# A change to a kernel

A Trainium2 kernel in raw Bass. Each change is traced through the code before it is run; then its result is given, and at the end why.

## The inputs

From the reference program:

~~~python
kernel_name = 'mk_xattn_ffn_d2_seqx_r4_0787e5'
~~~

The reference program's inputs, by name, type and shape:

~~~text
x: float32 [2, 1024, 256]
ctx_1024: float32 [2, 77, 256]
L0_xattn_Wq: float32 [256, 16, 64]
L0_xattn_Wk: float32 [256, 16, 64]
L0_xattn_Wv: float32 [256, 16, 64]
L0_xattn_scale_q: float32 [64]
L0_xattn_scale_k: float32 [64]
L0_xattn_Wo: float32 [16, 64, 256]
L0_xattn_bo: float32 [256]
L0_ffn_router_w: float32 [256, 8]
L0_ffn_w_in: float32 [8, 256, 256]
L0_ffn_b_in: float32 [8, 256]
L0_ffn_w_out: float32 [8, 256, 256]
L0_ffn_b_out: float32 [8, 256]
L1_xattn_W: float32 [256, 512]
L1_xattn_b: float32 [256]
L1_ffn_router_w: float32 [8, 256]
L1_ffn_router_b: float32 [8]
L1_ffn_w1: float32 [8, 1024, 256]
L1_ffn_b1: float32 [8, 1024]
L1_ffn_w2: float32 [8, 256, 1024]
L1_ffn_b2: float32 [8, 256]
~~~

## The kernel

This version passes the check below. Parts that the changes do not touch are left out, as marked.

~~~python
import math
from contextlib import ExitStack
import concourse.bass as bass
from concourse import mybir
F32, F16, I32, U32 = mybir.dt.float32, mybir.dt.float16, mybir.dt.int32, mybir.dt.uint32
ALU = mybir.AluOpType
ACT = mybir.ActivationFunctionType
AX = mybir.AxisListType
P = 128
RSQRT_SEED = 0x5F3759DF
def product(shape):
    r = 1
# ... lines 13 to 25 left out
class LayerNorm:
    def __init__(self, n, sem, region, at, ps, D, tiles):
        self.n, self.ps = n, ps
        self.full32, at = carve(region, at, [2, D], F32)
        self.rows, at = carve(region, at, [2, 2 * D], F16)
        self.xT, at = carve(region, at, [2, 2 * D // P, P], F16)
# ... lines 32 to 35 left out
        self.before = n // 2 * tiles
# ... lines 37 to 43 left out
def slots_of_tiles(rows, experts, tiles):
    return (rows + experts * (tiles * P - 1)) // (tiles * P)
def build(nc, x, ctx_t, wq, wk, wv, scale_q, scale_k, wo, bo, rw0, w_in0, b_in0, w_out0, b_out0,
          cw1_t, cw2_t, cb, rw1_t, rb1, w1_t, b1, w2_t, b2, out):
    T, D = x.shape
    DC = D // P
    NT = T // P
    NB = 2
    L = ctx_t.shape[1] // NB
    DH = scale_q.shape[0]
    HE = wq.shape[1]
    NH = HE // DH
    NP = NH // 2
    PW = 2 * L
    NS = NH * L
    KC = math.ceil(NS / P)
    E = rw0.shape[1]
# ... lines 61 to 64 left out
    LAG = 2
# ... lines 66 to 68 left out
    CH = 1024
# ... lines 70 to 73 left out
    VW_STEPS = NB * math.ceil(L * NH / P) // VW_STEP
    with ExitStack() as ctx:
# ... lines 76 to 78 left out
        def sem(name):
            if name not in sems:
                sems[name] = ctx.enter_context(nc.semaphore(name))
            return sems[name]
        W1R = sb("w1_region", [P, 16384], F32)
        W2R = sb("w2_region", [P, 16384], F32)
        WBR = sb("wb_region", [P, 8192], F32)
        X = sb("x_res", [P, NT, D], F32)
        SLR = sb("slot_region", [P, 4096], F32)
        STG = sb("staging", [P, 2, CH], F32)
        w1s, _ = carve(W1R, 0, [E * 2 * DC * H1], F16)
        w2s, _ = carve(W2R, 0, [E * 2 * (H1 // P) * D], F16)
        wb_in, at = carve(WBR, 0, [E * 2 * DC * H0], F16)
        wb_out, at = carve(WBR, at, [E * 2 * (H0 // P) * D], F16)
# ... lines 93 to 96 left out
        zt, at = carve(W1R, 0, [NP, NB, 2 * P + PW], F32)
        pb2, at = carve(W1R, at, [KC * P], F32)
        at += 4 * D * 4
        onehot0, _ = carve(W1R, 32768, [NT, P, 2], F16)
        ln0 = LayerNorm(0, sem, W1R, at, half(0, 0), D, NT)
        ln1 = LayerNorm(1, sem, W1R, ln0.end, half(0, 1), D, NT)
        ctx_s, at = carve(W1R, ln1.end, [DC, NB * L], F32)
        cw2, at = carve(W1R, at, [DC, D], F32)
        cmb, at = carve(W1R, at, [DC, NB, P], F32)
        cmean, at = carve(W1R, at, [DC, NB], F32)
        cb_s, at = carve(W1R, at, [NB, D], F32)
        route0, _ = carve(W1R, ln1.end, [1700], F32)
        assert at <= 65536
        wk_s, at = carve(WBR, 0, [DC, HE], F32)
        wv_s, at = carve(WBR, at, [DC, HE], F32)
        wo_s, at = carve(WBR, at, [NP, D], F32)
        assert at <= 32768
        wq_h, at = carve(W2R, 0, [DC, HE], F16)
        wq_l, at = carve(W2R, at, [DC, HE], F16)
        kbh, at = carve(W2R, at, [NP, NB, 2, L], F16)
        kbl, at = carve(W2R, at, [NP, NB, 2, L], F16)
        vw, at = carve(W2R, at, [NB, KC, 2, D], F16)
        qsq, at = carve(W2R, at, [NP, P], F32)
        pb01, at = carve(W2R, at, [2, KC * P], F32)
        qh, at = carve(W2R, at, [NP, P], F16)
        ql, at = carve(W2R, at, [NP, P], F16)
        k_heads, at = carve(W2R, at, [3, NB * L], F32)
        rs, at = carve(W2R, at, [2, NH], F32)
        pt, _ = carve(SLR, 0, [2, 2, KC, P], F16)
        bo_row, at = carve(W2R, at, [D], F32)
        ident_f, at = carve(W2R, at, [P], F32)
        head_sum, at = carve(W2R, at, [NP, NH], F32)
        x_st6, at = carve(W2R, at, [NT, 6], F32)
        x_mv, at = carve(W2R, at, [NT, 2], F32)
        x_rv, at = carve(W2R, at, [NT, 2], F32)
        assert at <= 65536
        pb = [pb01[:, 0, :], pb01[:, 1, :], pb2]
        kf = pb[0][:, 0:NP * NB * L].rearrange("p (j c) -> p j c", j=NP)
        ksq = pb[1][:, 0:NP * NB * L].rearrange("p (j c) -> p j c", j=NP)
        head_spread = pb2[0:NH, 0:NP * P].rearrange("h (j f) -> h j f", j=NP)
        ident_h = sb("ident_h", [P, P], F16)
        before = sb("before", [P, P], F16)
# ... lines 139 to 145 left out
        ctx_bias = sb("ctx_bias", [P, NB, 2, D], F16)
# ... lines 147 to 162 left out
        gates = sb("gates", [P, 2, NT], F32)
# ... lines 164 to 178 left out
        PRE = len(chunks)
# ... lines 180 to 188 left out
        for store, src in ((w1s, w1_t), (w2s, w2_t)):
            v = store.rearrange("p (e s n) -> p e s n", s=2, n=per)
            for e in range(E):
                for part in range(per // CH):
                    c = slice(part * CH, (part + 1) * CH)
# ... lines 194 to 196 left out
        own = A_CH - (B_CH - PRE)
# ... lines 198 to 202 left out
        WITH_SLOTS = range(PRE + A_CH, NCH - LATE)
# ... lines 204 to 207 left out
        spare, _ = carve(W2R, (E - 2) * 2 * CH * 4, [2, CH], F32)
        RINGED = range(PRE + A_CH + 2, NCH - LATE - 2)
# ... lines 210 to 226 left out
        for layer, (H, wa, wb, b_s) in enumerate(((H0, wb_in, wb_out, b_in0_s), (H1, w1s, w2s, b1_s))):
# ... lines 228 to 234 left out
            m.rows, at = carve(SLR, at, [m.RING, m.A, (2 * D, ROW1)[layer]], F16)
            m.y, at = carve(SLR, at, [m.YB, m.A, D], F32)
            if layer == 0:
# ... lines 238 to 242 left out
                m.b2, _ = carve(W2R, 65536 - 8192, [E * D], F32)
            else:
# ... lines 245 to 248 left out
                m.b2, _ = carve(WBR, 24576, [E * D], F32)
            moes.append(m)
        w_slot = STG[:, :, :].rearrange("p a b -> p (a b)").bitcast(F16).rearrange("p (s n) -> p s n", n=H1)
        NG_BUF = 3
        yg, at = carve(WBR, 0, [NG_BUF, 2, D], F32)
        ln2 = LayerNorm(2, sem, WBR, at, half(0, 0), D, NT)
        ln3 = LayerNorm(3, sem, WBR, ln2.end, half(1, 0), D, NT)
        onehot1, at = carve(SLR, 0, [NT, P, 2], F16)
        route1, at = carve(SLR, at, [1700], F32)
        second, at = carve(SLR, at, [NQS[1]], F32)
        slot_gates, at = carve(SLR, at, [NQS[1]], F32)
        assert ln3.end <= 24576 and at <= 16384
        token_gates = gates[:, :, :].rearrange("p c t -> p (c t)").rearrange("p (t c) -> p t c", c=2)
# ... lines 262 to 287 left out
        kq_ps = bank[0][0:NH, 0:NB * L]
# ... lines 289 to 299 left out
        LAST = slice(FULL * 6, NH)
# ... lines 301 to 332 left out
        def _(sp):
# ... lines 334 to 360 left out
            def turn_norm(o, i):
# ... lines 362 to 364 left out
                sp.dma_start(o.xT[:, i % 2], o.rows[:, i % 2, :], transpose=True).then_inc(norm_turned(o, i)[0], 16)
# ... lines 366 to 369 left out
            load(X[:, 0:q4, :], xv[:, 0:q4, :], "x_loaded0")
# ... lines 371 to 374 left out
            for h in range(2):
                load(sks[h * DH:(h + 1) * DH, 0:1], scale_q.rearrange("(e o) -> e o", o=1), "scales_loaded")
                load(sks[h * DH:(h + 1) * DH, 1:2], scale_k.rearrange("(e o) -> e o", o=1), "scales_loaded")
# ... lines 378 to 381 left out
            for b in range(NB):
                load(cb_s[:, b, :], cb.partition_broadcast(P), "cb_loaded")
            for g in range(1, 4):
                load(X[:, g * q4:(g + 1) * q4, :], xv[:, g * q4:(g + 1) * q4, :], f"x_loaded{g}")
# ... lines 386 to 393 left out
            sp.wait_ge(sem("vw_done"), NB * KC)
            rows_v = [r.rearrange("(t p) d -> t p d", p=P) for r in rows_dram]
            def keep_rows(o, i):
                sp.wait_ge(o.lo, i + 1)
                kept = rows_v[0][i] if o.n == 1 else rows_v[1][i, :, 0:D].bitcast(F16)
                sp.dma_start(kept, o.rows[:, i % 2, :]).then_inc(sem(f"rows_kept{o.n}_{i % 2}"), 16)
            stage(PRE)
            stage(PRE + 1)
            turn_norm(ln0, 5)
            for i in range(NT):
# ... lines 404 to 408 left out
                stage(PRE + 2 + i)
# ... lines 410 to 436 left out
            for t in (slice(0, NT // 2), slice(NT // 2, NT)):
                sp.dma_start(ov[:, t, :], X[:, t, :]).then_inc(sem("residual_out"), 16)
# ... lines 439 to 442 left out
            for j in range(AT_ONCE, m.NSLOT):
# ... lines 444 to 446 left out
                sp.dma_start(m.xT[:, j % m.XB, :, :], m.rows[:, j % m.RING, 0, 0:2 * D],
# ... lines 448 to 450 left out
        def _(pool):
# ... lines 452 to 461 left out
            link(g.memset(flat[0:DH, 0:NP * NH:NH + 2], 1.0))
            g.memset(flat[DH:P, 1:NP * NH:NH + 2], 1.0).then_inc(sem("heads_ready"), 1)
# ... lines 464 to 467 left out
            link(g.affine_select(out=spread, in_=spread, compare_op=ALU.is_ge, fill=0.0, base=0,
                                 pattern=[[1, NP * P]], channel_multiplier=-DH))
            g.affine_select(out=spread, in_=spread, compare_op=ALU.is_ge, fill=0.0, base=DH - 1,
                            pattern=[[-1, NP * P]], channel_multiplier=DH).then_inc(sem("spread_ready"), 1)
            def x_rstd(g4):
                pool.wait_ge(sem("x_variances"), g4 + 1)
                n = slice(g4 * NT // 4, (g4 + 1) * NT // 4)
                link(g.tensor_tensor(x_rv[:, n, 0], x_mv[:, n, 1], neghalf[:, 0:1].to_broadcast([P, NT // 4]), ALU.pow))
                link(g.tensor_tensor(x_rv[:, n, 1], x_mv[:, n, 0], x_rv[:, n, 0], ALU.mult))
                g.tensor_scalar(x_rv[:, n, 1], x_rv[:, n, 1], -1.0, None, ALU.mult).then_inc(sem("x_rstd"), 1)
# ... lines 478 to 502 left out
            g.iota(iota_r[:, :, :], pattern=[[1, P], [0, 2]], base=0, channel_multiplier=0,
                   allow_small_or_imprecise_dtypes=True).then_inc(sem("consts_ready"), 1)
            def split_lo(k):
                pool.wait_ge(sem("chunk_scaled"), scaled(k))
                g.tensor_tensor(chunks[k][2], staged(k), chunks[k][1], ALU.subtract).then_inc(sem(f"chunk_lo{k % 2}"), 1)
            def rstd(o, i):
# ... lines 509 to 513 left out
                g.tensor_scalar(r[:, 1:2], mv[:, o.n, i % 2, 0:1], r[:, 0:1], -1.0, ALU.mult, ALU.mult).then_inc(o.rstd, 1)
            def norm_lo(o, i):
                pool.wait_ge(o.hi, i + 1)
                r = o.rows[:, i % 2, :]
                g.tensor_tensor(r[:, D:2 * D], o.full32[:, i % 2, :], r[:, 0:D], ALU.subtract).then_inc(o.lo, 1)
            def q_rms(i):
                pool.wait_ge(sem("q_ms"), i + 1)
                v = rq[:, i % 2, :]
                link(g.tensor_tensor(v, v, neghalf[:, 0:1].to_broadcast([P, NH]), ALU.pow))
            def p_rows(i):
                return pb[i % 3][:, 0:NS].rearrange("p (h k) -> p h k", k=L)
            def scale_scores(i):
                pool.wait_ge(sem("scores_shifted"), i + 1)
                g.tensor_tensor(p_rows(i), p_rows(i), rq[:, i % 2, :, None].to_broadcast([P, NH, L]),
                                ALU.mult).then_inc(sem("scores_scaled"), 1)
            def norm_weights(i):
# ... lines 530 to 535 stand in the diff
                    scale_scores(s - 3)
                if 3 <= s < 6:
                    x_rstd(s - 2)
                if 0 <= s - 6 < NT and s < NT + 2:
                    rstd(ln1, s - 6)
                if 0 < s < PRE and s % 2 == 0:
                    split_lo(s)
                if 0 <= s - 4 < NT:
                    norm_weights(s - 4)
                if 0 <= s - 6 < NT and s >= NT + 2:
                    rstd(ln1, s - 6)
                if 0 <= s - 6 < NT and (PRE + s - 6) % 2 == 0:
                    split_lo(PRE + s - 6)
            def gather_rows(layer, j):
                m = moes[layer]
                for a in range(m.A):
# ... lines 552 to 560 left out
                    g.indirect_dma_start(
                        out=m.rows[:, j % m.RING, a, :].bitcast((F16, U32)[layer]), out_offset=None,
# ... lines 563 to 565 left out
            def slot_rows(layer):
                pool.wait_ge(sem("routed"), 2 * layer + 1)
                for b in range(2):
                    pool.wait_ge(sem(f"rows_kept{1 + 2 * layer}_{b}"), 16 * (NT // 2))
# ... lines 570 to 584 left out
            def gather_y(layer, i, ring):
                n = ring.shape[1]
                for c in range(2):
                    if i >= n:
                        pool.wait_ge(sem(f"y_used{layer}"), 2 * (i - n) + c + 1)
                    g.indirect_dma_start(
                        out=ring[:, i % n, c, :], out_offset=None, in_=y_dram,
                        in_offset=bass.IndirectOffsetOnAxis(ap=slots[:, i, c:c + 1], axis=0)).then_inc(
                        sem(f"y_gathered{layer}_{i % n}"), 16)
            def scatter_y(j):
# ... lines 595 to 600 left out
                g.indirect_dma_start(
                    out=out, out_offset=bass.IndirectOffsetOnAxis(ap=back[:, j:j + 1], axis=0),
                    in_=m.y[:, j % m.YB, 0, :], in_offset=None, compute_op=ALU.add).then_inc(sem("y_scattered"), 16)
            slot_rows(0)
            for s in range(NT + 6):
                if s < NT:
                    gather_y(0, s, yg)
                if s >= 6:
                    norm_lo(ln3, s - 6)
# ... lines 610 to 613 left out
        def _(act):
            s_ = nc.scalar
            def split_hi(k):
# ... lines 617 to 619 left out
                s_.activation(chunks[k][1], staged(k), ACT.Copy, scale=WS).then_inc(sem(f"chunk_hi{k % 2}"), 1)
                if by_pool(k):
                    act.wait_ge(sem(f"chunk_hi{k % 2}"), k // 2 + 1)
                    s_.activation(staged(k), staged(k), ACT.Copy, scale=WS).then_inc(sem("chunk_scaled"), 1)
            for g, js in enumerate(trios):
                act.wait_ge(sem("k_done"), g + 1)
                s_.activation(ksq[:, js[0]:js[-1] + 1, :], k_home[g][:, 0:len(js) * PW].rearrange(
                    "p (j c) -> p j c", c=PW), ACT.Square).then_inc(sem("k_sq"), 1)
            def norm(o, i):
# ... lines 629 to 635 left out
                s_.activation(o.full32[:, i % 2, :], X[:, i, :], ACT.Identity, bias=r[:, 1:2], scale=r[:, 0:1]).then_inc(
                    o.full, 1)
            def norm_hi(o, i):
                act.wait_ge(o.full, i + 1)
                if i >= 2:
# ... lines 641 to 644 left out
                    if o.n in (1, 3):
                        act.wait_ge(sem(f"rows_kept{o.n}_{i % 2}"), 16 * (i // 2))
                s_.activation(o.rows[:, i % 2, 0:D], o.full32[:, i % 2, :], ACT.Copy).then_inc(o.hi, 1)
            norm(ln0, 0)
            norm_hi(ln0, 0)
            for k in range(2):
                split_hi(k)
            act.wait_ge(sem("zt_zeroed"), 1)
            for g, js in enumerate(trios):
                act.wait_ge(sem("vt_done"), g + 1)
                for h in range(2):
                    rows = slice(h * DH, (h + 1) * DH)
                    s_.activation(zt[rows, js[0]:js[-1] + 1, :, P + h * L:P + (h + 1) * L],
                                  v_home[g][rows, 0:len(js) * PW].rearrange("p (j b k) -> p j b k", b=NB, k=L),
                                  ACT.Copy).then_inc(sem("vt_copied"), 1)
            norm(ln0, 1)
            norm_hi(ln0, 1)
# ... lines 662 to 671 stand in the diff
                s_.activation(vw[:, b, c:c + 2, 0, :], vw_pair(n), ACT.Copy, scale=WS).then_inc(sem("vw_hi"), 1)
            def aggregated(n):
                return min(n + 1, NT) + max(0, n - 2)
            def root(n):
                act.wait_ge(sem("variances"), aggregated(n))
                at = 2 * (n % 2)
                s_.activation(rows2_var[:, at:at + 2], rows2_mv[:, n % 2, :, 1], ACT.Sqrt, bias=ln_eps[:, 0:1],
                              scale=1.0).then_inc(sem("roots"), 1)
            def norm_later(o, i, n):
                act.wait_ge(sem("offsets"), n + 1)
                if i >= 2:
                    act.wait_ge(o.lo, i - 1)
                k = 2 * (n % 2) + o.n - 2
                s_.activation(o.full32[:, i % 2, :], X[:, i, :], ACT.Identity, bias=rows2_off[:, k:k + 1],
                              scale=rows2_rstd[:, k:k + 1]).then_inc(o.full, 1)
            def columns(o, i, user, earlier=0):
# ... lines 688 to 690 left out
                s_.activation(o.xT[:, i % 2], o.ps, ACT.Copy).then_inc(o.cols, 1)
            def q_hi(i):
# ... lines 693 to 695 left out
                s_.activation(qh, q_ps, ACT.Copy).then_inc(sem("q_hi"), 1)
                if i >= 1:
                    act.wait_ge(sem("ssq_done"), i)
                s_.activation(qsq, q_ps, ACT.Square, scale=1.0 / WS).then_inc(sem("q_sq"), 1)
            def exp(i):
                act.wait_ge(sem("scores_scaled"), i + 1)
                v = pb[i % 3][:, 0:NS]
                s_.activation(v, v, ACT.Exp, scale=1.0 / (WS * WS)).then_inc(sem("exp_done"), 1)
            def pt_hi(i, n):
# ... lines 705 to 708 left out
                s_.activation(pt[:, i % 2, 0, a:b, :], bank[6 + (NG * i + n) % 2][:, 0:(b - a) * P].rearrange(
                    "p (c t) -> p c t", t=P), ACT.Copy, scale=PS).then_inc(sem("pt_hi"), 1)
            for s in range(NT + 9):
# ... lines 712 to 726 left out
                if 0 <= s - 6 < NT:
                    split_hi(PRE + s - 6)
# ... lines 729 to 741 left out
                if 2 <= s < PRE:
                    split_hi(s)
            def route(layer):
                act.wait_ge(sem("route_shift"), layer + 1)
                r = routes[layer]
                s_.activation(r[:, 7 * P:7 * P + NT * E], r[:, 0:NT * E], ACT.Exp, scale=1.0 / WS).then_inc(
                    sem("route_exp"), 1)
            def slot_cols(layer, j):
# ... lines 750 to 753 left out
                s_.activation(m.xT[:, j % 2], slot_columns(m, j), ACT.Copy).then_inc(sem("slot_cols"), 1)
            def gelu(layer, j):
                v = moes[layer].g[:, j % 2]
                act.wait_ge(sem("h_biased"), made(layer, j + 1))
                s_.activation(v, v, ACT.Gelu_apprx_tanh).then_inc(sem("gelu"), 1)
            def hidden_hi(layer, j):
# ... lines 760 to 764 left out
                s_.activation(m.hh[:, j % 2], v, ACT.Copy).then_inc(sem("h_hi"), 1)
# ... lines 766 to 780 left out
            s_.activation(root_ready[:, :], ln_eps[:, :], ACT.Sqrt)
            for s in range(NT + 7):
# ... lines 783 to 787 left out
                    norm_later(ln3, s - 5, s - 2)
                if 0 <= s - 2 < NT:
                    norm_later(ln2, s - 2, s - 2)
                if 0 <= s - 3 < NT:
                    columns(ln2, s - 3, "linear_done")
                if 0 <= s - 5 < NT:
                    norm_hi(ln3, s - 5)
                if 0 <= s - 2 < NT:
                    norm_hi(ln2, s - 2)
            route(1)
            def gate(j):
                m = moes[1]
                act.wait_ge(sem("y_ready"), made(1, j + 1))
                v = m.y[:, j % m.YB, 0, :]
                s_.activation(v, v, ACT.Copy, scale=slot_gates[:, j:j + 1]).then_inc(sem("y_gated"), 1)
            n = NSLOTS[1]
# ... lines 804 to 813 stand in the diff
                gate(j)
        @block.vector
        def _(dve):
            v = nc.vector
            chain = [0]
            def link(ins):
                chain[0] += 1
                ins.then_inc(sem("dve_chain"), 1)
                dve.wait_ge(sem("dve_chain"), chain[0])
            v.memset(kbh, 0.0).then_inc(sem("kb_zeroed"), 1)
            v.memset(kbl, 0.0).then_inc(sem("kb_zeroed"), 1)
            def mark(ins):
                chain[0] += 1
                ins.then_inc(sem("dve_chain"), 1)
                return chain[0]
            def x_stats(tiles):
                quarter = NT // 4
                for i in tiles:
                    if i % quarter == 0:
                        dve.wait_ge(sem(f"x_loaded{i // quarter}"), 16)
                    made_st = mark(v.bn_stats(x_st6[:, i, :], X[:, i, :]))
# ... lines 835 to 841 left out
            def norm_lo(o, i):
                dve.wait_ge(o.hi, i + 1)
                r = o.rows[:, i % 2, :]
                v.tensor_tensor(r[:, D:2 * D], o.full32[:, i % 2, :], r[:, 0:D], ALU.subtract).then_inc(o.lo, 1)
            x_stats(range(NT // 4))
            for g, js in enumerate(trios):
                dve.wait_ge(sem("k_sq"), g + 1)
                v.tensor_copy(kf[:, js[0]:js[-1] + 1, :], k_home[g][:, 0:len(js) * PW].rearrange(
                    "p (j c) -> p j c", c=PW)).then_inc(sem("k_copied"), 1)
            def stats(o, i):
                link(v.bn_stats(st6[:, o.n, :], X[:, i, :]))
# ... lines 853 to 856 left out
            norm_lo(ln0, 0)
            kp, y, t = (k_heads[0:NH, n, :] for n in range(3))
            dve.wait_ge(sem("k_ssq"), 1)
            link(v.tensor_scalar(kp, kq_ps, 1.0 / DH, RMS_EPS, ALU.mult, ALU.add))
            link(v.tensor_scalar(y.bitcast(I32), kp.bitcast(I32), -0.5, float(RSQRT_SEED), ALU.mult, ALU.add))
            for n in range(3):
                link(v.tensor_tensor(t, y, y, ALU.mult))
                link(v.scalar_tensor_tensor(out=t, in0=t, scalar=-0.5, in1=kp, op0=ALU.mult, op1=ALU.mult))
                ins = v.scalar_tensor_tensor(out=y, in0=t, scalar=1.5, in1=y, op0=ALU.add, op1=ALU.mult)
# ... lines 866 to 869 left out
            def k_norm():
                dve.wait_ge(sem("scales_loaded"), 4 * 16)
                link(v.tensor_tensor(sks[:, 2:3], sks[:, 0:1], sks[:, 1:2], ALU.mult))
                link(v.tensor_scalar(sks[:, 3:4], sks[:, 2:3], WS / math.sqrt(DH), None, ALU.mult))
                dve.wait_ge(sem("k_spread"), 1)
                cut = 2 * 3 * NB * L
                row = pb[0][:, 0:cut].rearrange("p (b c) -> p b c", b=2)
                v.scalar_tensor_tensor(out=row, in0=row, scalar=sks[:, 3:4], in1=PSUM[:, 3:5, 0:3 * NB * L],
                                       op0=ALU.mult, op1=ALU.mult)
                row = pb[0][:, cut:NS]
                v.scalar_tensor_tensor(out=row, in0=row, scalar=sks[:, 3:4], in1=PSUM[:, 5, 0:NS - cut],
                                       op0=ALU.mult, op1=ALU.mult).then_inc(sem("k_normed"), 1)
            def mean():
                dve.wait_ge(sem("ctx_loaded"), 16)
                link(v.tensor_reduce(cmean, ctx_s.rearrange("p c (b k) -> p c b k", b=NB), axis=AX.X, op=ALU.add))
                v.tensor_scalar(cmb, cmean[:, :, :, None].to_broadcast([P, DC, NB, P]), 1.0 / L, None,
                                ALU.mult).then_inc(sem("mean_ready"), 1)
            def mean_bias():
                dve.wait_ge(sem("cb_loaded"), 32)
                dve.wait_ge(sem("mean_done"), 1)
                v.tensor_tensor(cb_s, vw_pair(0), cb_s, ALU.add).then_inc(sem("ctx_bias_ready"), 1)
                dve.wait_ge(sem("ctx_bias_ready"), 1)
                link(v.tensor_scalar(ctx_bias[:, :, 0, :], cb_s, WS, None, ALU.mult))
                link(v.scalar_tensor_tensor(out=ctx_bias[:, :, 1, :], in0=cb_s, scalar=WS,
                                            in1=ctx_bias[:, :, 0, :], op0=ALU.mult, op1=ALU.subtract))
            def vw_lo(n):
                dve.wait_ge(sem("vw_hi"), n // 2 + 1)
                b, c = divmod(n, KC)
# ... lines 898 to 909 stand in the diff
                    dve.wait_ge(sem("chunk_lo0"), k // 2)
                v.scalar_tensor_tensor(out=chunks[k][2], in0=staged(k), scalar=WS, in1=chunks[k][1],
                                       op0=ALU.mult, op1=ALU.subtract).then_inc(sem(f"chunk_lo{k % 2}"), 1)
            def q_ms(i):
                dve.wait_ge(sem("ssq_done"), i + 1)
                if i >= 6:
                    dve.wait_ge(sem("logits_done"), i - 5)
                if i >= 2:
                    dve.wait_ge(sem("scores_scaled"), i - 1)
                v.tensor_scalar(rq[:, i % 2, :], SSQ, 1.0 / DH, RMS_EPS, ALU.mult, ALU.add).then_inc(sem("q_ms"), 1)
            def shift(i):
                dve.wait_ge(sem("scores_done"), i + 1)
                full = score_banks[:, 0:FULL, :, :]
                last = score_banks[:, FULL, 0:NH - FULL * 6, :]
                v.tensor_reduce(mxs[:, 0:FULL * 6].rearrange("p (b h) -> p b h", b=FULL), full, axis=AX.X, op=ALU.max)
                link(v.tensor_reduce(mxs[:, LAST], last, axis=AX.X, op=ALU.max))
                if i == 0:
                    dve.wait_ge(sem("kb_ready"), 2)
# ... lines 928 to 930 left out
                v.tensor_tensor(row[:, 0:FULL * 6, :].rearrange("p (b h) k -> p b h k", b=FULL), full,
                                mxs[:, 0:FULL * 6].rearrange("p (b h) -> p b h", b=FULL)[:, :, :, None].to_broadcast(
                                    [P, FULL, 6, L]), ALU.subtract)
                v.tensor_tensor(row[:, LAST, :], last, mxs[:, LAST][:, :, None].to_broadcast([P, NH - FULL * 6, L]),
                                ALU.subtract).then_inc(sem("scores_shifted"), 1)
            def sums(i):
# ... lines 937 to 939 left out
                link(v.tensor_reduce(rs[:, i % 2, :], pb[i % 3][:, 0:NS].rearrange("p (h k) -> p h k", k=L), axis=AX.X,
                                     op=ALU.add))
                v.reciprocal(rs[:, i % 2, :], rs[:, i % 2, :]).then_inc(sem("row_sums"), 1)
            def pt_lo(i, n):
                a, b = groups[n]
                dve.wait_ge(sem("pt_hi"), NG * i + n + 1)
                v.scalar_tensor_tensor(out=pt[:, i % 2, 1, a:b, :], in0=bank[6 + (NG * i + n) % 2][
                    :, 0:(b - a) * P].rearrange("p (c t) -> p c t", t=P), scalar=PS, in1=pt[:, i % 2, 0, a:b, :],
                    op0=ALU.mult, op1=ALU.subtract).then_inc(sem("pt_lo"), 1)
            def q_lo(i):
                dve.wait_ge(sem("q_sq"), i + 1)
                v.tensor_tensor(ql, q_ps, qh, ALU.subtract).then_inc(sem("q_lo"), 1)
            def add_attn(i):
                dve.wait_ge(sem("attn_done"), i + 1)
                dve.wait_ge(ln0.full, i + 1)
                v.scalar_tensor_tensor(out=X[:, i, :], in0=o_ps, scalar=1.0 / (WS * PS), in1=X[:, i, :],
                                       op0=ALU.mult, op1=ALU.add).then_inc(sem("attn_added"), 1)
# ... lines 957 to 967 left out
                        sem("logits_read"), 1)
            for s in range(NT + 9):
                if 0 <= s - 2 < NT:
                    q_lo(s - 2)
                for n in vw_at(s - 1)[::2]:
                    vw_lo(n)
                if s == VW_STEPS:
                    mean_bias()
                if 0 <= s - 6 < NT:
                    add_attn(s - 6)
                if 2 <= s < 6:
                    x_stats(range(3 * s - 2, 3 * s + 1))
                if 0 <= s - 6 < NT:
                    stats(ln1, s - 6)
                if 0 <= s - 5 < LEAD:
                    pt_lo(s - 5, 0)
# ... lines 984 to 989 stand in the diff
                    q_ms(s - 2)
                if s == NT + 5:
                    tops(0, range(12, 14))
                if s == NT + 7:
                    tops(0, range(15, 16))
                if 0 <= s - 2 < NT:
                    shift(s - 2)
                if s == 0:
                    split_lo(0)
                    split_lo(1)
                if 2 <= s < NT:
                    norm_lo(ln0, s)
                if s == 0:
                    norm_lo(ln0, 1)
                if LEAD < s - 3 < NT:
                    sums(s - 3)
                if 0 <= s - 6 < NT:
                    norm_lo(ln1, s - 6)
                if LEAD <= s - 4 < NT:
                    pt_lo(s - 4, 0)
# ... lines 1010 to 1022 stand in the diff
                NQ, NSLOT = NQS[layer], NSLOTS[layer]
                def cut(n):
                    return r[:, n * P:n * P + NT * E]
                def te(a):
                    return a.rearrange("p (t e) -> p t e", e=E)
                ex = cut(0)
                both = r[:, P:3 * P].rearrange("p (c n) -> p c n", c=2)
                pos = cut(3)
                hot = hot_of(layer)
                counts = r[:, 1216:1216 + 64]
                dve.wait_ge(sem("logits_read"), NT * (layer + 1))
                if layer == 0:
                    dve.wait_ge(sem("consts_ready"), 1)
                ranks = ranked_of(layer)[:, :, 0:2].rearrange("p t c -> p c t")
                for c in range(2):
                    chosen = v.tensor_tensor(te(both[:, c, :]), ranks[:, c, :, None].to_broadcast([P, NT, E]),
# ... lines 1039 to 1041 left out
                v.tensor_tensor(hot.rearrange("p t e -> p (t e)"), both[:, 0, :], both[:, 1, :], ALU.add).then_inc(
                    sem("hot"), 1)
                v.tensor_tensor(te(ex), lg[:, :, :], lg[:, :, 0:1].to_broadcast([P, NT, E]), ALU.subtract).then_inc(
# ... lines 1045 to 1049 left out
                def gates_of():
                    dve.wait_ge(sem("route_exp"), layer + 1)
                    link(v.tensor_reduce(sums, te(cut(7)), axis=AX.X, op=ALU.add))
                    second_exp = te(cut(7))[:, :, 1]
                    if layer == 0:
                        link(v.reciprocal(gates[:, 0, :], sums))
                        v.tensor_tensor(gates[:, 1, :], gates[:, 0, :], second_exp, ALU.mult).then_inc(sem("gates_ready"), 1)
                    else:
                        link(v.reciprocal(token_gates[:, :, 0], sums))
                        v.scalar_tensor_tensor(out=token_gates[:, :, 1], in0=second_exp, scalar=-1.0,
                                               in1=token_gates[:, :, 0], op0=ALU.add, op1=ALU.mult).then_inc(
# ... lines 1061 to 1064 left out
                link(v.tensor_scalar(padded, RANKS[:, NT, :], TO_SLOTS, -TO_SLOTS, ALU.add, ALU.add))
                link(v.tensor_tensor_scan(ends[:, 1:E + 1], ones8[:, :], padded, -ALMOST_HALF, ALU.mult, ALU.add))
                link(v.tensor_tensor(te(pos), RANKS[:, 0:NT, :], base[:, None, :].to_broadcast([P, NT, E]), ALU.add))
                link(v.tensor_tensor(both, both, pos[:, None, :].to_broadcast([P, 2, NT * E]), ALU.mult))
                where = r[:, 768:768 + 2 * NT].rearrange("p (c t) -> p c t", c=2)
                link(v.tensor_reduce(where, both.rearrange("p c (t e) -> p c t e", e=E), axis=AX.X, op=ALU.add))
                where = where.rearrange("p c t -> p t c")
                rr, qq = (r[:, k:k + NT].bitcast(F16).rearrange("p (t c) -> p t c", c=2) for k in (1280, 1296))
                link(v.tensor_scalar(qq, where, TO_SLOTS, -TO_SLOTS, ALU.add, ALU.add))
                link(v.scalar_tensor_tensor(out=rr, in0=where, scalar=ALMOST_HALF, in1=qq, op0=ALU.add, op1=ALU.subtract))
# ... lines 1075 to 1081 left out
                v.tensor_tensor(at_q, at_q, per_token(tokens[:, :, :], NQ), ALU.mult).then_inc(sem("places"), 1)
                for half in range(2):
                    n = slice(half * NT // 2, (half + 1) * NT // 2)
# ... lines 1085 to 1088 left out
                v.tensor_scalar(index[:, 0:NQ], found, -1.0, 0.0, ALU.add, ALU.max).then_inc(sem("routed"), 1)
                if layer == 0:
                    link(v.tensor_scalar(slots[:, :, :], where, ALMOST_HALF, None, ALU.add))
# ... lines 1092 to 1095 left out
                link(v.tensor_reduce(es, ge_e, axis=AX.X, op=ALU.add))
                link(v.tensor_copy(expert[:, 0, 0:NSLOT], es))
                v.tensor_scalar(expert[:, 1, 0:NSLOT], es, float(2 * DC * moes[layer].H), None, ALU.mult).then_inc(
# ... lines 1099 to 1102 left out
                if layer == 1:
# ... lines 1104 to 1106 left out
                    link(v.scalar_tensor_tensor(out=empty, in0=found, scalar=0.0, in1=behind, op0=ALU.is_equal,
                                                op1=ALU.mult))
                    v.tensor_tensor(back, found, empty, ALU.add).then_inc(sem("back_ready"), 1)
            def slot_gate(j):
                m = moes[1]
                dve.wait_ge(*gathered(1, j))
                pair = m.rows[:, j % m.RING, 0, 2 * D:ROW1].bitcast(F32)
                v.scalar_tensor_tensor(out=slot_gates[:, j:j + 1], in0=pair[:, 1:2], scalar=second[:, j:j + 1],
                                       in1=pair[:, 0:1], op0=ALU.mult, op1=ALU.add).then_inc(sem("slot_gated"), 1)
            def expert_at(j):
                expert_of[j] = dve.value_load(expert[0:1, 0, j:j + 1], min_val=0, max_val=E - 1)
            def slot_weights(j, a):
# ... lines 1119 to 1121 left out
                half = slice(a * m.H // 2, (a + 1) * m.H // 2)
                src = m.wa[:, bass.ds(expert_of[j] * (2 * DC * m.H), 2 * DC * m.H)].rearrange("p (s n) -> p s n", n=m.H)
                v.tensor_copy(w_slot[:, :, half], src[:, :, half]).then_inc(sem("slot_weights"), 1)
            def slot_bias(layer, j):
# ... lines 1126 to 1130 left out
                v.scalar_tensor_tensor(out=m.g[:, j % 2], in0=hidden(m, j), scalar=1.0 / WS,
                                       in1=bias[:, :, None].to_broadcast([P, m.HC, m.SW]),
                                       op0=ALU.mult, op1=ALU.add).then_inc(sem("h_biased"), 1)
            def slot_lo(layer, j):
                m = moes[layer]
                dve.wait_ge(sem("h_hi"), made(layer, j + 1))
                v.tensor_tensor(m.hl[:, j % 2], m.g[:, j % 2], m.hh[:, j % 2], ALU.subtract).then_inc(sem("h_lo"), 1)
            def slot_out(layer, j):
# ... lines 1139 to 1146 left out
                v.scalar_tensor_tensor(out=m.y[:, j % m.YB], in0=slot_banks(m, j), scalar=1.0 / WS,
                                       in1=b2[:, None, :].to_broadcast([P, m.A, D]),
                                       op0=ALU.mult, op1=ALU.add).then_inc(sem("y_ready"), 1)
# ... lines 1150 to 1156 left out
            def slots_of_first():
                for k in WITH_SLOTS[0:EARLY]:
                    split_lo(k)
# ... lines 1160 to 1164 left out
                for s in range(n + LAG + 2):
                    if 0 <= s - LAG - 2 < n:
                        slot_out(0, s - LAG - 2)
# ... lines 1168 to 1172 left out
                    if 0 <= s - LAG < n:
                        slot_lo(0, s - LAG)
                    if s - 1 in RIDES:
                        split_lo(RIDES[s - 1])
            def slots_of_last():
# ... lines 1178 to 1182 left out
                for s in range(-1, n):
                    if s - LAG - 1 >= 0:
                        slot_out(1, s - LAG - 1)
                    if s == n - 1:
                        slot_out(1, s - LAG)
# ... lines 1188 to 1201 left out
                        slot_bias(1, s)
                    if 1 <= s < n - 2:
                        slot_lo(1, s - 1)
                slot_out(1, n - LAG)
                slot_lo(1, n - 1)
                slot_out(1, n - 1)
            def add_linear(i):
                dve.wait_ge(ln2.full, i + 1)
                dve.wait_ge(sem("linear_done"), i + 1)
                v.scalar_tensor_tensor(out=X[:, i, :], in0=c_ps[i % 2], scalar=1.0 / WS, in1=X[:, i, :],
                                       op0=ALU.mult, op1=ALU.add).then_inc(sem("linear_added"), 1)
            route(0)
            slots_of_first()
            for k in range(NCH - LATE, NCH):
                split_lo(k)
            dve.wait_ge(sem("rb_loaded"), 16)
# ... lines 1218 to 1229 stand in the diff
                    dve.wait_ge(sem("y_used0"), 2 * a + 1)
                    v.scalar_tensor_tensor(out=X[:, a, :], in0=yg[:, a % NG_BUF, 1, :], scalar=gates[:, 1, a:a + 1],
                                           in1=X[:, a, :], op0=ALU.mult, op1=ALU.add).then_inc(sem("y_used0"), 1)
                if 0 <= b < NT:
                    dve.wait_ge(sem("linear_added"), b + 1)
                    stat_b = mark(v.bn_stats(st6[:, ln3.n, :], X[:, b, :]))
                if 0 <= a < NT:
                    dve.wait_ge(sem("y_used0"), 2 * a + 2)
                    stat_a = mark(v.bn_stats(st6[:, ln2.n, :], X[:, a, :]))
                n = s - 2
                if 0 <= n < NT + 3:
                    if 0 <= b - 2:
                        dve.wait_ge(ln3.full, b - 1)
                    if 0 <= a - 2:
                        dve.wait_ge(ln2.full, min(NT, a - 1))
                    own = rows2_mv[:, n % 2]
                    if 0 <= b < NT:
                        dve.wait_ge(sem("dve_chain"), stat_b)
                        v.bn_aggr(own[:, 1, :], st6[:, ln3.n, :]).then_inc(sem("variances"), 1)
# ... lines 1249 to 1256 stand in the diff
                    link(v.reciprocal(rows2_rstd[:, k:k + 2], rows2_var[:, k:k + 2]))
# ... lines 1258 to 1263 stand in the diff
        @block.tensor
        def _(pe):
            t = nc.tensor
            def mm(o, a, b, start, stop):
                return t.matmul(o, a, b, start=start, stop=stop)
            def three(o, ah, al, bh, bl, first, last):
                mm(o, ah, bh, first, False)
                mm(o, ah, bl, False, False)
                return mm(o, al, bh, False, last)
            pe.wait_ge(sem("ctx_loaded"), 16)
            pe.wait_ge(sem("wk_loaded"), 16)
            pe.wait_ge(sem("heads_ready"), 1)
            def idle_work(count, home=2):
                for _ in range(count):
                    mm(bank[home], ident_h[:, :], wc[:, 0, :, :].rearrange("p a d -> p (a d)"), True, True)
            def projected(home, w, done):
# ... lines 1280 to 1301 left out
            pe.wait_ge(sem("consts_ready"), 1)
# ... lines 1303 to 1315 left out
            def mean_linear():
                pe.wait_ge(sem("mean_ready"), 1)
                pe.wait_ge(sem("cw2_loaded"), 16)
                pe.wait_ge(sem("vw_ready"), NB * KC // 2 - 1)
                for b in range(NB):
# ... lines 1321 to 1323 left out
            def transposed(o, i):
# ... lines 1325 to 1328 left out
                for c in range(2 * DC):
                    last = t.transpose(o.ps[:, c, :], o.rows[:, i % 2, c * P:(c + 1) * P], ident_h[:, :])
                last.then_inc(o.tr, 1)
            def q_proj(i):
                pe.wait_ge(*norm_turned(ln0, i))
                if i == 0:
                    pe.wait_ge(sem("chunk_lo0"), 1)
# ... lines 1336 to 1339 left out
                for j in range(NP):
                    w = slice(j * P, (j + 1) * P)
# ... lines 1342 to 1345 left out
            def scores(i):
                pe.wait_ge(sem("q_lo"), i + 1)
                if i == 0:
                    pe.wait_ge(sem("kb_ready"), 2)
                if i >= 1:
                    pe.wait_ge(sem("scores_shifted"), i)
                b = i // (NT // NB)
                for j in range(NP):
                    kh = kbh[:, j, b].rearrange("p a k -> p (a k)")
                    kl = kbl[:, j, b].rearrange("p a k -> p (a k)")
# ... lines 1356 to 1361 left out
            def weights_t(i, n):
                if n == 0:
                    pe.wait_ge(sem("weights_ready"), i + 1)
                if i == 0 and n == 0:
                    pe.wait_ge(sem("vw_ready"), NB * KC // 2)
# ... lines 1367 to 1374 left out
            def attn(i):
# ... lines 1376 to 1378 left out
                b = i // (NT // NB)
# ... lines 1380 to 1383 left out
            def logits(layer, o, i):
# ... lines 1385 to 1388 left out
                if i == 0:
                    pe.wait_ge(sem("chunk_lo0"), PRE // 2)
                    pe.wait_ge(sem("chunk_lo1"), PRE // 2)
                if i >= NT - 3 + layer:
                    pe.wait_ge(sem("logits_read"), read_before(layer, i))
                if layer == 1 and i == 0:
                    pe.wait_ge(sem("y_used0"), 1)
                if layer == 0:
                    pe.wait_ge(sem("scores_shifted"), min(NT, i + 6))
                home = log_home(layer, i)
                for n in range(2 * layer):
                    mm(home, ident_h[:, :], rb_halves[:, n, :], n == 0, False)
                for dc in range(DC):
                    last = three(home, o.xT[:, i % 2, dc, :], o.xT[:, i % 2, DC + dc, :], rws[:, 0, layer, dc, :],
                                 rws[:, 1, layer, dc, :], dc == 0 and layer == 0, dc == DC - 1)
                last.then_inc(sem("logits_done"), 1)
            IDLE_AT = {NT + 1: 10, NT + 4: 12, NT + 5: 10}
            for s in range(NT + 9):
                if 0 <= s - 5 < LEAD:
                    weights_t(s - 5, 0)
                    weights_t(s - 5, 1)
                if BY_PE <= s - 7 < NT:
# ... lines 1411 to 1417 stand in the diff
                    scores(s - 2)
                if 0 <= s - 5 < NT:
                    weights_t(s - 5, 2)
                if 0 <= s - 8 < NT:
                    logits(0, ln1, s - 8)
                if 0 <= s - 1 < NT:
                    q_proj(s - 1)
                for n in vw_at(s):
                    v_wo(n)
                if s == VW_STEPS - 1:
                    mean_linear()
                if s in IDLE_AT:
                    idle_work(IDLE_AT[s])
                if LEAD <= s - 4 < NT:
                    weights_t(s - 4, 0)
                    if s == NT + 2:
                        idle_work(7)
# ... lines 1435 to 1437 left out
            def route(layer):
# ... lines 1439 to 1445 left out
                idle_work(5, (2, 0)[layer])
# ... lines 1447 to 1454 left out
                idle_work(14)
# ... lines 1456 to 1467 left out
                idle_work(10 if layer else 14)
            weights_at = {}
            def slot_tr(layer, j):
# ... lines 1471 to 1475 left out
                for a in range(m.A):
                    for c in range(2 * DC):
                        last = t.transpose(cols[:, c, a * P:(a + 1) * P], m.rows[:, j % m.RING, a, c * P:(c + 1) * P],
# ... lines 1479 to 1495 left out
            def slot_up_last(j):
# ... lines 1497 to 1503 left out
                for a in range(2):
                    pe.wait_ge(sem("slot_weights"), 2 * j + a + 1)
                    for hc in range(a * m.HC // 2, (a + 1) * m.HC // 2):
                        w = slice(hc * P, (hc + 1) * P)
# ... lines 1508 to 1513 left out
            def slot_down(layer, j):
# ... lines 1515 to 1520 left out
                for hc in range(m.HC):
                    wh = m.wb[:, bass.ds(e + hc * D, D)]
                    wl = m.wb[:, bass.ds(e + (per + hc * D), D)]
                    for a in range(m.A):
                        c = slice(a * P, (a + 1) * P)
# ... lines 1526 to 1528 left out
            def slots_of(layer):
                m = moes[layer]
                n = m.NSLOT
                pe.wait_ge(sem("routed"), 2 * (layer + 1))
                chunks_in = B_CH if layer == 0 else NCH
                pe.wait_ge(sem("chunk_lo0"), chunks_in // 2)
                pe.wait_ge(sem("chunk_lo1"), chunks_in // 2)
                for s in range(n + LAG + 1):
                    if s < n:
                        weights_at[s] = pe.value_load(expert[0:1, 1, s:s + 1], min_val=0, max_val=(E - 1) * 2 * DC * m.H)
                        if layer == 0 or s == 0:
                            slot_tr(layer, s)
                    early = layer == 1 and s == n
                    if early:
                        slot_down(layer, s - LAG - 1)
                    if 0 <= s - 1 < n:
                        if layer == 0:
# ... lines 1546 to 1551 stand in the diff
                pe.wait_ge(ln2.cols, i + 1)
                if i >= 2:
                    pe.wait_ge(sem("linear_added"), i - 1)
                xT = ln2.xT[:, i % 2]
                for dc in range(DC):
                    three(c_ps[i % 2], xT[:, dc, :], xT[:, DC + dc, :], wc[:, 0, dc, :], wc[:, 1, dc, :], dc == 0, False)
                for n in range(2):
                    last = mm(c_ps[i % 2], ident_h[:, :], ctx_bias[:, i // (NT // NB), n, :], False, n == 1)
                last.then_inc(sem("linear_done"), 1)
            route(0)
            slots_of(0)
            for s in range(NT + 8):
                if s in (NT + 4, NT + 5):
                    idle_work(8 if s == NT + 4 else 4, 0)
                if 0 <= s - 3 < NT:
                    transposed(ln2, s - 3)
# ... lines 1568 to 1575 left out
def kernel(**inputs):
# ... lines 1577 to 1580 left out
    D = a["x"].shape[-1]
    P_ = 128
    E = a["L0_ffn_b_in"].shape[0]
# ... lines 1584 to 1616 left out
    T = arrays["x"].shape[0]
    rows = 1 + T + slots_of_tiles(2 * T, E, 1) * P
    out = nc.dram_tensor("out", (rows, D), F32, kind="ExternalOutput").ap()
# ... lines 1620 to 1622 left out
~~~

## The check

Each version is built for the chip and then run in the instruction-level simulator with its race detector on. The run must end, and the outputs must be finite and agree with the reference within bounds. A version can fail by a data race, a semaphore race, a deadlock, NaN or inf, wrong values, a read of memory that it has not written, or a refusal by the build. The simulator fills memory that was never written with NaN and refuses most reads of bytes that still belong to an earlier tile.

## Change 1, to the kernel above

~~~diff
--- before.py
+++ after.py
@@ -530,6 +530,11 @@
                 pool.wait_ge(sem("row_sums"), i + 1)
                 g.tensor_tensor(p_rows(i), p_rows(i), rs[:, i % 2, :, None].to_broadcast([P, NH, L]),
                                 ALU.mult).then_inc(sem("weights_ready"), 1)
+            pool.wait_ge(sem("consts_ready"), 1)
+            pool.wait_ge(sem("kb_hi"), 2)
+            g.tensor_tensor(kbl[DH:P, :, :, 1, :], kf[DH:P].rearrange("p j (b k) -> p j b k", b=NB),
+                            kbh[DH:P, :, :, 1, :], ALU.subtract).then_inc(sem("kb_ready"), 1)
+            pool.wait_ge(sem("kb_ready"), 2)
             for s in range(NT + 9):
                 if 0 <= s - 3 < NT:
                     q_rms(s - 3)
@@ -662,10 +667,8 @@
             def k_hi():
                 act.wait_ge(sem("k_normed"), 1)
                 act.wait_ge(sem("kb_zeroed"), 2)
-                for h in range(2):
-                    rows = slice(h * DH, (h + 1) * DH)
-                    s_.activation(kbh[rows, :, :, h, :], kf[rows].rearrange("p j (b k) -> p j b k", b=NB),
-                                  ACT.Copy).then_inc(sem("kb_hi"), 1)
+                s_.activation(kbh[0:DH, :, :, 0, :], kf[0:DH].rearrange("p j (b k) -> p j b k", b=NB),
+                              ACT.Copy).then_inc(sem("kb_hi"), 1)
             def vw_hi(n):
                 act.wait_ge(sem("vw_done"), n + 2)
                 b, c = divmod(n, KC)
@@ -804,10 +807,10 @@
             for j in range(AT_ONCE):
                 slot_cols(1, j)
             for j in range(n):
-                if j == n - 1:
+                if j >= n - 2:
                     gate(j - LAG)
                 gelu(1, j)
-                if LAG <= j < n - 1:
+                if LAG <= j < n - 2:
                     gate(j - LAG)
                 hidden_hi(1, j)
             for j in range(n - LAG, n):
@@ -898,12 +901,14 @@
                 w = vw[:, b, c:c + 2]
                 v.scalar_tensor_tensor(out=w[:, :, 1, :], in0=vw_pair(n), scalar=WS, in1=w[:, :, 0, :], op0=ALU.mult,
                                        op1=ALU.subtract).then_inc(sem("vw_ready"), 1)
-            def k_lo():
-                for h in range(2):
-                    dve.wait_ge(sem("kb_hi"), h + 1)
-                    rows = slice(h * DH, (h + 1) * DH)
-                    v.tensor_tensor(kbl[rows, :, :, h, :], kf[rows].rearrange("p j (b k) -> p j b k", b=NB),
-                                    kbh[rows, :, :, h, :], ALU.subtract).then_inc(sem("kb_ready"), 1)
+            def k_halves():
+                dve.wait_ge(sem("kb_zeroed"), 2)
+                dve.wait_ge(sem("k_normed"), 1)
+                v.tensor_copy(kbh[DH:P, :, :, 1, :], kf[DH:P].rearrange("p j (b k) -> p j b k", b=NB)).then_inc(
+                    sem("kb_hi"), 1)
+                dve.wait_ge(sem("kb_hi"), 2)
+                v.tensor_tensor(kbl[0:DH, :, :, 0, :], kf[0:DH].rearrange("p j (b k) -> p j b k", b=NB),
+                                kbh[0:DH, :, :, 0, :], ALU.subtract).then_inc(sem("kb_ready"), 1)
             def split_lo(k):
                 dve.wait_ge(sem(f"chunk_hi{k % 2}"), k // 2 + 1)
                 if k >= WITH_SLOTS.start and k % 2 == 0:
@@ -984,6 +989,8 @@
                     pt_lo(s - 5, 1)
                 if 0 <= s - 4 < LEAD + 1:
                     sums(s - 4)
+                if 0 <= s - 7 < NT - 1 and (PRE + s - 7) % 2:
+                    split_lo(PRE + s - 7)
                 if 0 <= s - 5 < NT:
                     pt_lo(s - 5, 2)
                 if 0 <= s - 2 < NT:
@@ -1010,13 +1017,13 @@
                     pt_lo(s - 4, 1)
                 if s == 0:
                     k_norm()
-                    k_lo()
+                    k_halves()
                 if s == 2:
                     mean()
                 if s == 3:
                     split_lo(3)
                 tops(0, tops_at(0, s))
-                if 0 <= s - 6 < NT and (PRE + s - 6) % 2:
+                if s - 6 == NT - 1 and (PRE + s - 6) % 2:
                     split_lo(PRE + s - 6)
             def route(layer):
                 r = routes[layer]
@@ -1218,12 +1225,13 @@
             link(v.tensor_scalar(rb_halves[:, 0, :], rbb[:, :], WS, None, ALU.mult))
             link(v.scalar_tensor_tensor(out=rb_halves[:, 1, :], in0=rbb[:, :], scalar=WS, in1=rb_halves[:, 0, :],
                                         op0=ALU.mult, op1=ALU.subtract))
+            def first_result(a):
+                dve.wait_ge(sem(f"y_gathered0_{a % NG_BUF}"), 32 * (a // NG_BUF + 1))
+                v.scalar_tensor_tensor(out=X[:, a, :], in0=yg[:, a % NG_BUF, 0, :], scalar=gates[:, 0, a:a + 1],
+                                       in1=X[:, a, :], op0=ALU.mult, op1=ALU.add).then_inc(sem("y_used0"), 1)
+            first_result(0)
             for s in range(NT + 9):
                 a, b = s - 2, s - 5
-                if 0 <= a < NT:
-                    dve.wait_ge(sem(f"y_gathered0_{a % NG_BUF}"), 32 * (a // NG_BUF + 1))
-                    v.scalar_tensor_tensor(out=X[:, a, :], in0=yg[:, a % NG_BUF, 0, :], scalar=gates[:, 0, a:a + 1],
-                                           in1=X[:, a, :], op0=ALU.mult, op1=ALU.add).then_inc(sem("y_used0"), 1)
                 if 0 <= b < NT:
                     add_linear(b)
                 if 0 <= a < NT:
@@ -1249,8 +1257,8 @@
                     if 0 <= a < NT:
                         dve.wait_ge(sem("dve_chain"), stat_a)
                         v.bn_aggr(own[:, 0, :], st6[:, ln2.n, :]).then_inc(sem("variances"), 1)
-                if 0 <= s - 3 < NT:
-                    norm_lo(ln2, s - 3)
+                if 0 <= a < NT - 1:
+                    first_result(a + 1)
                 if 0 <= n < NT + 3:
                     dve.wait_ge(sem("roots"), n + 1)
                     k = 2 * (n % 2)
@@ -1258,6 +1266,8 @@
                     v.scalar_tensor_tensor(out=rows2_off[:, k:k + 2], in0=own[:, :, 0], scalar=-1.0,
                                            in1=rows2_rstd[:, k:k + 2], op0=ALU.mult, op1=ALU.mult).then_inc(
                         sem("offsets"), 1)
+                if 0 <= s - 3 < NT:
+                    norm_lo(ln2, s - 3)
                 tops(1, tops_at(1, s))
             route(1)
             slots_of_last()
@@ -1411,7 +1421,7 @@
                     pe.wait_ge(sem("attn_added"), min(NT, s - 5))
                     transposed(ln1, s - 7)
                 if s == 2:
-                    for _ in range(8):
+                    for _ in range(4):
                         mm(o_ps, ident_h[:, :], wq_h[:, 0, 0:D], True, True)
                         mm(o_ps, ident_h[:, :], wq_h[:, 0, D:2 * D], True, True)
                 if 0 <= s - 2 < NT:
@@ -1546,6 +1556,8 @@
                             slot_up_first(s - 1)
                         else:
                             slot_up_last(s - 1)
+                    if layer == 1 and s == n + LAG:
+                        idle_work(9, 0)
                     if 0 <= s - LAG - 1 < n and not early:
                         slot_down(layer, s - LAG - 1)
             def linear(i):
~~~

### Trace

1. The hunks in order.
- H1, Pool, before its main loop: waits on `consts_ready` 1 and `kb_hi` 2, writes `kbl[DH:P,:,:,1,:]` from `kf[DH:P]` and `kbh[DH:P,:,:,1,:]`, increments `kb_ready`, waits on `kb_ready` 2.
- H2, ACT `k_hi`: copies only the half `h=0`; one `kb_hi` increment instead of two.
- H3, ACT layer-1 loop: `gate(j - LAG)` goes ahead of `gelu` for j = n-2 as well.
- H4, DVE `k_halves`: copies `kbh[DH:P,...,1,:]`, increments `kb_hi`, waits for 2, writes `kbl[0:DH,...,0,:]`, increments `kb_ready`.
- H5, H6, DVE: odd `split_lo` moves from step s-6 to s-7, except the last tile.
- H7 to H9, DVE: `first_result(a+1)` runs one trip early; `norm_lo(ln2, s-3)` moves behind `offsets`.
- H10, PE: 4 filler pairs into `o_ps` instead of 8.
- H11, PE: `idle_work(9, 0)` into `bank[0]` at layer 1, s = n+LAG.

2. Counts. `kb_hi` gets 1 from ACT and 1 from DVE; every printed wait is for 2, the full total, so neither waiter can be met by the wrong increment. `kb_ready` gets 1 from Pool and 1 from DVE; Pool, `shift(0)` and `scores(0)` all wait for 2. No wait for the value 1 remains in the printed lines.

3. Who writes `kbh` upper half before Pool reads it? DVE's `tensor_copy`, whose increment is part of `kb_hi` 2. It follows the memsets through `dve.wait_ge(sem("kb_zeroed"), 2)`. Pool's write of `kbl` follows the `kbl` memset through the chain `kb_zeroed` 2, DVE copy, `kb_hi` 2. `kf` is final at `k_normed` 1, which DVE and ACT both wait on before their increments. Is the first `scalar_tensor_tensor` of `k_norm`, with no increment of its own, covered? The Trainium skill, "PSUM — Partial Sum Buffer", states that the VectorE queue is strict FIFO, and the increment sits on the later instruction. The DVE reads of `kf` come after the explicit wait on that increment.

4. Is `kf` overwritten while Pool reads it? `kf` aliases `pb[0]`, first rewritten in `shift(0)` after `dve.wait_ge(sem("kb_ready"), 2)`, which now includes Pool's increment. Pool's own `scale_scores(0)` on `pb[0]` comes after `pool.wait_ge(sem("kb_ready"), 2)`. Both writers are held off.

5. Operand legality. With `PW = 2 * L` and `rows = slice(h * DH, (h + 1) * DH)` for two halves, DH:P is the upper 64 partitions. The Pool operands lie in `W2R`, all SBUF, so no PSUM is touched. Mixed F32 minus F16 into F16 is the form of Pool's `norm_lo`, and a `DH:P` slice is the form of Pool's `memset(flat[DH:P, ...])`. All three operands start at partition DH, with three free dims (NP, NB, L). The DVE copy has one input, and the DVE subtract has both inputs at partition 0.

6. Does Pool's new block close a cycle? Pool now stops until DVE ends `k_halves` at s=0. Among what DVE and ACT need from Pool before that, directly or through PE: `heads_ready`, `spread_ready`, `zt_zeroed`, all issued before the block. In DVE step 0: `split_lo(0)`, `split_lo(1)`, `norm_lo(ln0, 1)`, `k_norm`. ACT's `norm(ln0, 0/1)` needs `x_rstd` group 0; the loop calls `x_rstd(s - 2)` for s = 3, 4, 5, giving groups 1 to 3, so group 0 is called outside the loop, in lines left out that precede the block. Pool's `split_lo(s)` starts at s=2 and needs `chunk_scaled`. DVE's `split_lo(0)` has k=0 below `WITH_SLOTS.start`, so it waits only on `chunk_hi0`. Where ACT calls `k_hi` is left out. That position is unchanged and DVE already waited on it in step 0, before Pool's loop had work: its first actions come at s=2. No new edge runs back from the loop.

7. H5/H6 coverage. Offsets m = 0..NT-2 run at s = m+7, offset NT-1 at s = NT+5. Offset NT-2 runs at s = NT+5 too, earlier in the body. Of two adjacent offsets only one makes PRE+m odd, so each odd chunk is handled once and in rising order; the last s is below NT+9. The `chunk_lo1` total is unchanged.

8. Does the later `split_lo` block? ACT runs `split_hi(PRE + s - 6)` at step s, so chunk k+2 is split at ACT step m+8, and SP restages the buffer before that. DVE delivers `chunk_lo1` for k at step m+7, before `pt_lo(s-5, 2)`. For m=1: DVE s=8 first runs `q_lo(6)`, `add_attn(2)`, which need ACT step 8 at most, while the ACT wait for chunk k+2 is at step 9. SP's loop, with `stage(PRE + 2 + i)`, also issues `turn_norm` and `keep_rows` in lines 404 to 408, left out. `turn_norm(ln0, 5)` precedes the loop, so trip i turns about tile i+6 after `stage(PRE+2+i-1)`, which needs chunk PRE+i-1, now finished at DVE step i+6. `q_proj(i+6)` runs at PE step i+7, `q_lo(i+6)` at DVE step i+8. DVE step i+6 needs neither. PE's `logits(0, ln1, 0)` waits for only PRE//2 chunks.

9. H7 to H9, `y_used0` by hand. `first_result(0)` gives 1. s=2 (a=0): wait 1, second gives 2, stats wait 2, `first_result(1)` gives 3. s=3: wait 3, then 4, then 5. Last, a=NT-1: wait 2NT-1, gives 2NT, and `a < NT - 1` stops a further call. The sequence is the old one. `first_result(a+1)` waits for `y_gathered0`; Pool issues `gather_y(0, a+1)` after `y_used0` 2(a-2)+2, long met, and after `norm_lo(ln3, a-6)`, which needs ACT step a-1, fed by `offsets` of DVE step a-1. For a=7: gather 8 needs 12, the count is 16. The writes to `X[:, a+1]` touch a tile nothing else uses in that trip.

10. Does `first_result(0)` lose a wait? The `gates` it reads were written in `route(0)`, with linked DVE instructions between. Before, only `tops(1, tops_at(1, s))` for s = 0, 1 preceded it. PE's `y_used0` 1 wait at `logits(1, ·, 0)` is met earlier by that amount only, and that call still needs `ln3` rows of DVE step 5 and later.

11. `norm_lo(ln2, s-3)` after `offsets`. It needs `ln2.hi` from ACT step s-1. `roots` n+1 must not depend on `ln2.lo` of the same step. `norm_later(ln2, i)` at ACT step i+2 waits `o.lo` i-1, tile i-2, given at DVE step i+1, and `offsets` i+1 from DVE step i+2. The lo count arrives one step earlier. `columns(ln2, s-3)` at ACT step s needs PE `transposed`, which needs lo from DVE step s; `root(s-2)` sits in lines 783 to 787, ahead of `norm_later` and `columns` in that step. No cycle forms.

12. H3. Gates run for j = LAG..n-3, then n-2, n-1, giving 0..n-3 in order, and the tail gives n-2, n-1. `gate(n-4)` waits on `slot_out(1, n-4)`, at DVE s = n-1 by `s - LAG - 1`. DVE `slot_bias(1, n-2)` was at s = n-2. Does `slot_out(n-4)` need `gelu(n-2)`? It needs PE `slot_down(n-4)` at s = n-1, after `slot_up_last(n-2)`, and `slot_lo(n-4)` at DVE s = n-3. `slot_up_last(n-2)` needs weights and a free hidden bank from `h_biased`, not `gelu(n-2)`. DVE work at s = n-2 in lines 1188 to 1201 is left out; the printed `slot_lo` is limited to `s < n - 2`.

13. H10 removes matmuls with no waits. H11 writes all of `bank[0]` with no wait, after `slot_down(1, n-2)` at s = n+1 and before `slot_down(1, n-1)`. If bank 0 held `hidden(m, n-1)` or a `slot_banks` result, DVE's read could be unordered. `slot_down(n-2)` waits on hidden halves of n-2, which order `slot_bias(n-2)` but not plainly `slot_bias(n-1)`. The bank map of `hidden` and `slot_banks` is left out. The printed lines give bank 0 to `half(0, 0)`, `half(0, 1)`, `kq_ps` and filler, in layer-1 `route` too; in layer 1 the `slot_tr` call of `slots_of` runs only at s=0, so transposed columns there are long read.

14. No printed line shows a fault. The open items are the bank-0 filler, a possible race depending on unseen bank assignments, and the unseen SP order. The riskiest visible access is Pool's read of `kf[DH:P]`, closed by `pool.wait_ge(sem("kb_hi"), 2)` before and `dve.wait_ge(sem("kb_ready"), 2)` after. The forecast is a pass.

Verdict before the run: it passes the check (chance of passing: 66 in 100).

### Result

The version passed the check.

## Why change 1 passed

A near version failed with a data race:

~~~text
RaceCondition: Serialization hazard (Pool instruction with Q7 core 0 reading SBUF partitions 64-79 then Pool instruction with Q7 core 4 reading SBUF partitions 64-79): the earlier instruction is Pool instruction #38 and engine Pool is only synchronized with Pool instructions through #37 when the current instruction issues; two Q7 cores both reading, or both writing, the same 16 SBUF partitions at the same time can corrupt data and hang the Pool engine (seen on trn2 hardware). Make the Pool engine wait for the earlier instruction's completion before it issues the current one.
Earlier instruction:
[cut]
~~~

From that version to this one:

~~~diff
--- before.py
+++ after.py
@@ -535,4 +535,5 @@
             g.tensor_tensor(kbl[DH:P, :, :, 1, :], kf[DH:P].rearrange("p j (b k) -> p j b k", b=NB),
                             kbh[DH:P, :, :, 1, :], ALU.subtract).then_inc(sem("kb_ready"), 1)
+            pool.wait_ge(sem("kb_ready"), 2)
             for s in range(NT + 9):
                 if 0 <= s - 3 < NT:
~~~

The weakest place was the new Pool `g.tensor_tensor(kbl[DH:P, :, :, 1, :], kf[DH:P]..., kbh[DH:P, :, :, 1, :], ALU.subtract)`. Its operands start at partition DH, and Q7 cores are counted from the operand's start partition, so core 0 reads partitions 64-79. The Pool instructions of the loop work on full-partition tiles, where core 4 reads 64-79.

The rule comes from the message: two Q7 cores reading the same 16 partitions at once can corrupt data and hang Pool. The Trainium skill, "GPSIMD Engine Reference", adds that consecutive Pool instructions are no barrier between cores.

The message's text for the earlier instruction is cut, but this subtract is the only printed Pool instruction that reads operands starting at partition DH, and the one line that differs is the wait directly after it. The later one is likely `split_lo(2)` at s=2, the first printed Pool work in the loop, whose only printed wait is `chunk_scaled`. Pool was synchronized only through #37. The line `pool.wait_ge(sem("kb_ready"), 2)` closes this: the value 2 needs the subtract's own completion increment as well as DVE's.

The passing kernel's `g.memset(flat[DH:P, ...])` also starts at DH. What covers it lies partly in left-out lines; the added `pool.wait_ge(sem("consts_ready"), 1)` covers the `iota` ahead of the subtract. The simulator pass settles nothing about the chip.

The trace in hindsight. The pass was reached without the real cause. Step 4 quoted `pool.wait_ge(sem("kb_ready"), 2)` only as a guard on `pb[0]`, and step 5 noted the DH start only for legality; neither tested the Q7 overlap. The counts of step 2 carried the forecast.

Step 11's "The lo count arrives one step earlier" holds on a recount: `o.lo` reaches i-1 at DVE step i+1, and `offsets` reaches i+1 at step i+2, where n = s-2 = i. False in part: step 14 calls Pool's read of `kf[DH:P]` closed by `pool.wait_ge(sem("kb_hi"), 2)` and `dve.wait_ge(sem("kb_ready"), 2)`. The near version has both waits and still failed; Pool's own wait on `kb_ready` is needed as well.

The pass settles, in the simulator, the bank-0 filler (step 13) and the SP order (step 8). Steps 6, 8, 11, 12 and 13 rested on left-out lines.

To carry over. When a change adds a Pool compute instruction whose operands start at a partition other than 0, check that a wait or an explicit drain on Pool stands between it and each Pool instruction, before or after it, in which a different Q7 core also reads, or also writes, the same 16 SBUF partitions, even where the two share no data.
